# A change to a kernel

A Trainium2 kernel in raw Bass. Each change is traced through the code before it is run; then its result is given, and at the end why.

## The inputs

From the reference program:

~~~python
kernel_name = 'mk_adj_resnorm_d4_adj_r2_8c1f83'
~~~

The reference program's inputs, by name, type and shape:

~~~text
x: float32 [8, 1024, 128]
adj: float32 [8, 1024, 1024]
L0_gnn_Wq: float32 [128, 128]
L0_gnn_bq: float32 [128]
L0_gnn_Wk: float32 [128, 128]
L0_gnn_Wv: float32 [128, 128]
L0_gnn_bv: float32 [128]
L1_gnn_W: float32 [128, 128]
L1_gnn_b: float32 [128]
L2_gnn_W: float32 [128, 128]
L2_gnn_a: float32 [4, 64]
L3_gnn_B: float32 [128, 128]
~~~

## The kernel

This version passes the check below. Parts that the changes do not touch are left out, as marked.

~~~python
from contextlib import ExitStack
import concourse.bass as bass
from concourse import mybir
F32 = mybir.dt.float32
F16 = mybir.dt.float16
BF16 = mybir.dt.bfloat16
ALU = mybir.AluOpType
ACT = mybir.ActivationFunctionType
AX_X = mybir.AxisListType.X
P = 128
EPS = 1e-5
NEG = 10000.0
STEEP = 1e20
SLOPE1 = 0.01
SLOPE2 = 0.2
STEPS = 4
LOWEST = -3.0e38
TO_EIGHTS = 1.5 * 2.0 ** 26
class Graph:
    def __init__(self, base):
        self.base = base
        self.parity = base % 2
    def before(self, n=1):
        return Graph(self.base - n)
    def count(self, per, k=0):
        return self.base * per + k
    def count_own(self, per, k):
        return (self.base // 2) * per + k
def gnn_kernel(nc, x, adj, Wq, bq, Wk, WvT, bv, W1T, b1, W2, a2, B3, out):
    NB, N, D = x.shape
    T = N // P
    H = a2.shape[0]
    DH = D // H
    SCALE = float(D) ** -0.5
    VW = 2 * DH + 2
    HW = DH + 1
# ... lines 37 to 40 left out
    sj_dram = nc.dram_tensor("sj_rows", (H, N), F32).ap()
# ... lines 42 to 50 left out
    ORDER = {
# ... lines 52 to 56 left out
    STEP_TILES = {"full": every_tile, "last": [(h, t) for h, t in every_tile if t % 4 != 3]}
    ROWS = {"full": [0, 1, 2, 3], "last": [1, 2, 3]}
    assert H == 4
    PIECES = {"full": [slice(0, H // 2), slice(H // 2, H)], "last": [slice(h, h + 1) for h in range(H)]}
    NP = len(PIECES["full"])
    SPLIT_BY_DVE = {"full": 0, "last": 1}
    PACE = [0, 2, 2, 3, 3, 2, 2, 3]
    SLOTS = 3
    assert len(ORDER["full"]) % SLOTS == 0
    SHIFT = {"first": -len(ORDER["first"]) % SLOTS, "full": 0, "last": 0}
    OLDER = ("x2T", "wh", "sj", "mask", "c", "out3")
    ctx = ExitStack()
    with ctx:
        def sb(name, shape, dt):
            return ctx.enter_context(nc.sbuf_tensor(name, shape, dt))
        def sem(name):
            return ctx.enter_context(nc.semaphore(name))
        adjs = [sb(f"adj{p}", [P, T, N], F16) for p in range(2)]
        adjTs = [sb(f"adjT{p}", [P, T, N], F16) for p in range(2)]
        maskb = sb("maskb", [P, T, N], F16)
        cmat = sb("cmat", [P, 2, T, N], F16)
        C_OF = [cmat[:, 0, :, :], cmat[:, 1, :, :], maskb[:, :, :], cmat[:, 0, :, :]]
        C_LAST = [cmat[:, 0, :, :], cmat[:, 1, :, :], adjTs[NB % 2][:, :, :], maskb[:, :, :]]
        def values_in(buffer):
            return buffer.rearrange("p t n -> p (t n)")[:, 0:2 * T * H * VW].bitcast(F32)\
                .rearrange("p (t h c) -> p t h c", h=H, c=VW)
        VALS = {"full": values_in(cmat[:, 1, :, :]), "last": values_in(adjs[NB % 2][:, :, :])}
        probs = sb("probs", [P, 2, 2, 512], F32)
        msum = probs[:, :, :, :].rearrange("p a b c -> p (a b c)")[:, 0:T * H * HW]\
            .rearrange("p (t c) -> p t c", t=T)
        x0 = sb("x0", [P, T, D], F32)
        x1 = sb("x1", [P, T, D], F32)
        x2 = sb("x2", [P, T, D], F32)
        x3 = sb("x3", [P, T, D], F32)
        parts1 = sb("parts1", [P, 3, T, D], BF16)
        xT = sb("xT", [P, N], F32)
        qT = sb("qT", [P, N], F32)
        x2T = sb("x2T", [P, N], F32)
        agg1T, agg3T = qT, x2T
        vparts = sb("vparts", [P, T, H, 3, VW], BF16)
        flat = vparts[:, :, :, :, :].rearrange("p t h s c -> p (t h s c)")
        flat1 = parts1[:, :, :, :].rearrange("p s t d -> p (s t d)")
        qb, xb = flat1[:, 0:N], flat1[:, N:2 * N]
        parts3 = flat[:, 0:3 * N].rearrange("p (s t d) -> p s t d", s=3, d=D)
        vv = sb("vv", [P, T, D + 1], F32)
        wh = sb("wh", [P, T, D + 2 * H], F32)
        sjrow = sb("sjrow", [P, 2, N], F32)
        steps = sb("steps", [P, STEPS, N], BF16)
        sjbuf = sb("sjbuf", [P, N], F32)
        abc = sjbuf[:, 0:2 * D].rearrange("p (h s d) -> p h s d", h=H, s=2)
        sjT = sjbuf[0:H, :]
        num = sb("num", [P, T, HW], F32)
        num2 = sb("num2", [P, T, HW], F32)
        gatout = sb("gatout", [P, T, DH], F32)
        rest = sb("rest", [P, 4 * D], F32)
        identf = sb("identf", [P, P], F32)
        ident16 = sb("ident16", [P, P], F16)
        wq_s = sb("wq_s", [P, D], F32)
        wk_s = sb("wk_s", [P, D], F32)
        wqk = sb("wqk", [P, D], F32)
        wv_s = sb("wv_s", [P, D], F32)
        w1_s = sb("w1_s", [P, D], F32)
        b3_s = sb("b3_s", [P, D], F32)
# ... lines 120 to 144 left out
        ring = [ctx.enter_context(nc.psum_tensor(f"ring{s}", [P, 2, 512], F32)) for s in range(SLOTS)]
        Z = ctx.enter_context(nc.psum_tensor("Z", [P, 2, 512], F32))
        qk_in = sem("qk_in")
        wv_in = sem("wv_in")
        bv_in = sem("bv_in")
        heads_in = sem("heads_in")
        late_in = sem("late_in")
        x_in = sem("x_in")
        turned = [sem(f"adj_turned{p}") for p in range(2)]
        adj_in = [[sem(f"adj_in{p}_half{k}") for k in range(2)] for p in range(2)]
        stored = sem("stored")
        ident_made = sem("ident_made")
        dve_init = sem("dve_init")
        pool_init = sem("pool_init")
        act_init = sem("act_init")
        wqk_full = sem("wqk_full")
        full = {n: sem(f"{n}_full") for n in
                ("xT", "q", "v", "s", "st", "agg1", "out1", "x2T", "wh", "sj", "mask", "c", "agg3", "out3")}
        read = {n: sem(f"{n}_read") for n in full if n != "out3"}
        PER = {"xT": 1, "q": 1, "v": 1, "s": T, "st": T, "agg1": 2, "out1": 2,
# ... lines 165 to 184 left out
        split1 = sem("split1")
        split3 = sem("split3")
# ... lines 187 to 208 left out
        diag_added = sem("diag_added")
        block = ctx.enter_context(nc.Block())
        def slot(kind, name, k):
            return ring[(ORDER[kind].index((name, k)) + SHIFT[kind]) % SLOTS]
        def quarters(slot_):
            return slot_[:, :, :].rearrange("p b (a c) -> p (b a) c", a=2)
        def whole(slot_):
            return slot_[:, :, :].rearrange("p b c -> p (b c)")
        def by_tile(slot_):
            return whole(slot_).rearrange("p (t c) -> p t c", c=P)
        def rows_in(kind, o, h):
            return o.count(32, 16 * sum(1 for row in ROWS[kind] if row % 2 == h % 2 and row <= h))
        def diagonal_blocks(buffer):
            flat_ = buffer[:, :, :].rearrange("p t n -> p (t n)")
            return bass.AP(tensor=flat_.tensor, offset=flat_.offset, ap=[list(flat_.ap[0]), [N + P, T], [1, P]])
        def program(step):
            step("first", Graph(0))
            for n in range(1, NB):
                step("full", Graph(n))
            step("last", Graph(NB))
        @block.sync
        def _(sp):
            def load(dst, src, loaded):
                sp.dma_start(dst, src).then_inc(loaded, 16)
            def on_all_partitions(row, n):
                return row.rearrange("(a d) -> a d", a=1).broadcast_to([P, n])
            load(wq_s[:, :], Wq, qk_in)
            load(wk_s[:, :], Wk, qk_in)
            load(bqcol[:, 0:1], bq.rearrange("(p a) -> p a", a=1), qk_in)
            load(wv_s[:, :], WvT, wv_in)
            load(bv_s[:, :], on_all_partitions(bv, D), bv_in)
            load(wext[:, 0:D], W2, heads_in)
            load(sjbuf[:, 0:2 * D],
                 a2.rearrange("(a h) c -> a (h c)", a=1).broadcast_to([P, 2 * D]), heads_in)
            load(w1_s[:, :], W1T, late_in)
            load(b1_s[:, :], on_all_partitions(b1, D), late_in)
            load(b3_s[:, :], B3, late_in)
            def number(g):
                return g.base
            def spread_sj(o):
                sp.wait_ge(read["sj"], o.count(1, 1))
                sp.dma_start(sj_dram, sjT).then_inc(sj_kept, 16)
                sp.wait_ge(sj_kept, o.count(16, 16))
            def fetch_sj(kind, o, h):
                if h >= 2:
                    sp.wait_ge(step_made, o.count(H * T, sum(1 for tile in STEP_TILES[kind] if tile[0] < h - 1)))
                    if kind == "last":
                        sp.wait_ge(c_made, o.count(H * T, (h - 1) * T))
                sp.dma_start(sjrow[:, h % 2, :], sj_dram[h:h + 1, :].broadcast_to([P, N])).then_inc(sj_in[h % 2], 16)
            def store(g):
                for k in range(2):
                    ts = slice(4 * k, 4 * k + 4)
                    sp.wait_ge(normed[3], g.count(2, k + 1))
                    sp.dma_start(out_v[number(g)][:, ts, :], x3[:, ts, :]).then_inc(stored, 16)
            def turn_adj(g):
                if g.base >= 2:
                    sp.wait_ge(read["agg3"], g.before(2).count(2, 2))
                for t in range(T):
                    if t % 4 == 0:
                        sp.wait_ge(adj_in[g.parity][t // 4], g.count_own(16, 16))
                    sp.dma_start_transpose(adjTs[g.parity][:, :, t * P:(t + 1) * P], adjs[g.parity][:, t, :])\
                        .then_inc(turned[g.parity], 16)
            def step(kind, g):
                o = g.before()
                if kind != "last":
                    turn_adj(g)
                if kind != "first":
                    spread_sj(o)
                    for h in ROWS[kind]:
                        if kind == "full" and h == 2 and (g.base > 1):
                            store(o.before())
                        fetch_sj(kind, o, h)
                if kind == "last":
                    store(o.before())
                if kind != "last" and (g.base < NB - 1):
                    sp.wait_ge(y_made[0], g.count(2, 2))
                    sp.dma_start(x0[:, :, :], x_v[number(Graph(g.base + 1))]).then_inc(x_in, 16)
            program(step)
            store(Graph(NB - 1))
            sp.wait_ge(stored, 32 * NB)
        @block.gpsimd
        def _(pool):
            def load_adj(g):
                n = g.base
                for k in range(2):
                    ts = slice(4 * k, 4 * k + 4)
                    pool.dma_start(adjs[g.parity][:, ts, :], adj_v[n][:, ts, :]).then_inc(adj_in[g.parity][k], 16)
            pool.memset(identf[:, :], 0.0).then_inc(ident_made, 1)
            pool.wait_ge(ident_made, 1)
            pool.affine_select(out=identf[:, :], in_=identf[:, :], compare_op=ALU.not_equal, fill=1.0,
                               base=0, pattern=[[-1, P]], channel_multiplier=1).then_inc(ident_made, 1)
            load_adj(Graph(0))
            load_adj(Graph(1))
# ... lines 302 to 306 left out
            def bias_x0(g):
                pool.wait_ge(full["xT"], g.count(1, 1))
                pool.tensor_tensor(x0[:, :, :], x0[:, :, :], bv_s[:, :].unsqueeze(1).broadcast_to([P, T, D]),
                                   ALU.add).then_inc(x0_biased, 1)
            def degree_of(g):
                if g.base == 0:
                    pool.wait_ge(rowsums, T)
                else:
                    pool.wait_ge(maskb_made, g.count(T, T))
                pool.nop(nofuse=True)
                pool.tensor_scalar(neighbours[:, :], rowacc[g.parity][:, :], NEG * N, 1.0 / NEG, ALU.add, ALU.mult)\
                    .then_inc(degrees, 1)
                pool.wait_ge(degrees, g.count(4, 1))
                pool.tensor_scalar(degree[:, :], neighbours[:, :], 1.0, None, ALU.add).then_inc(degrees, 1)
                pool.tensor_tensor(rrow[:, :], neighbours[:, :], powers[:, :, 1], ALU.pow).then_inc(degrees, 1)
                pool.wait_ge(degrees, g.count(4, 2))
                pool.tensor_tensor(dcol[g.parity][:, :], degree[:, :], powers[:, :, 0], ALU.pow).then_inc(degrees, 1)
# ... lines 324 to 337 left out
            def norm_apply(layer, g, xn, k):
                ts = slice(4 * k, 4 * k + 4)
                pool.tensor_tensor(xn[:, ts, :], xn[:, ts, :], meanvar[:, layer, ts, 1:2].broadcast_to([P, 4, D]),
                                   ALU.subtract).then_inc(centred, 1)
                pool.wait_ge(centred, g.count(2, k + 1))
                pool.tensor_tensor(xn[:, ts, :], xn[:, ts, :], rstd[:, layer, ts].unsqueeze(2).broadcast_to([P, 4, D]),
                                   ALU.mult).then_inc(normed[layer], 1)
            def values_of(kind, o, n):
                vals, hs = VALS[kind], PIECES[kind][n]
                if n == 0:
                    pool.wait_ge(ex_made, o.count(1, 1))
                    pool.nop(nofuse=True)
                    for m in range(2):
                        pool.tensor_copy(vals[:, :, :, m * HW + DH], ex[:, m, :, :]).then_inc(vals_made, 1)
                heads = wh[:, :, 0:D].rearrange("p t (h d) -> p t h d", h=H)
                for m in range(2):
                    at = m * HW
                    pool.tensor_tensor(vals[:, :, hs, at:at + DH], heads[:, :, hs, :],
                                       ex[:, m, :, hs].unsqueeze(3).broadcast_to([P, T, hs.stop - hs.start, DH]),
                                       ALU.mult).then_inc(vals_made, 1)
            def take_off(kind, o, n, minus, into, part_made, made):
                hs = PIECES[kind][n]
                v = VALS[kind][:, :, hs, :]
                pool.wait_ge(part_made, o.count(NP, n + 1 - SPLIT_BY_DVE[kind]))
                pool.tensor_tensor(v if into is None else vparts[:, :, hs, into, :], v, vparts[:, :, hs, minus, :],
                                   ALU.subtract).then_inc(made, 1)
            def split_values(kind, o):
                pieces = len(PIECES[kind])
# ... lines 366 to 369 left out
                        rstd_of(3, o.before())
                    if 1 + SPLIT_BY_DVE[kind] <= n < pieces + 1:
                        take_off(kind, o, n - 1, 0, None, high_made, rest_made)
                    if n >= 2 + SPLIT_BY_DVE[kind]:
                        take_off(kind, o, n - 2, 1, 2, middle_made, low_made)
            def add_diagonal(g):
                pool.wait_ge(full["agg1"], g.count(2, 2))
                blocks = diagonal_blocks(adjTs[g.parity])
                pool.tensor_tensor(blocks, blocks, ident16[:, :].unsqueeze(1).broadcast_to([P, T, P]), ALU.add)\
                    .then_inc(diag_added, 1)
            def step(kind, g):
                o = g.before()
                if kind != "last":
                    bias_x0(g)
                if kind != "first":
                    split_values(kind, o)
                    if kind == "last":
                        rstd_of(3, o.before())
                if kind != "last":
                    rstd_of(0, g)
                if kind != "first":
                    add_diagonal(o)
                    rstd_of(2, o)
                    if o.base < NB - 2:
                        pool.wait_ge(full["mask"], o.count(2, 2))
                        pool.wait_ge(c_made, o.count(H * T, H * T))
                        load_adj(Graph(o.base + 2))
                if kind != "last":
                    degree_of(g)
                if kind != "first":
                    for k in range(2):
                        pool.wait_ge(split3, o.count(10, 5 * k + 1))
                        norm_apply(2, o, x3, k)
                if kind != "last":
                    for k in range(2):
                        rstd_of(1, g, [k])
            program(step)
            rstd_of(3, Graph(NB - 1))
        @block.scalar
        def _(act):
            act.dma_start(x0[:, :, :], x_v[0]).then_inc(x_in, 16)
            def take_query_weights():
                act.wait_ge(wqk_full, 1)
                act.activation(wqk[:, :], Z[:, 0, 0:D], ACT.Copy)
                act.activation(bqcol[:, 1:2], Z[:, 1, 0:1], ACT.Copy, scale=SCALE).then_inc(act_init, 1)
                act.wait_ge(act_init, 1)
            def sum_row(t):
                if t >= STEPS:
                    act.wait_ge(rowsums, t - STEPS + 1)
                act.activation(steps[:, t % STEPS, :], adjs[0][:, t, :], ACT.Copy, bias=-NEG, scale=NEG,
                               accum_out=rowacc[0][:, t:t + 1]).then_inc(rowsums, 1)
            def take(kind, g, name, k, dst, src):
                act.wait_ge(full[name], g.count(PER[name], k + 1))
                return act.activation(dst, src, ACT.Copy)
            def make_maskb(g, tiles):
                for t in tiles:
                    if t % 4 == 0:
                        act.wait_ge(full["st"], g.before().count(T, t + 4))
                    if t == 0 and (g.base > 1):
                        act.wait_ge(full["c"], g.before().count(2 * H, -2))
                        act.wait_ge(degrees, g.before().count(4))
                    if t % 4 == 0:
                        act.wait_ge(adj_in[g.parity][t // 4], g.count_own(16, 16))
                    act.activation(maskb[:, t, :], adjs[g.parity][:, t, :], ACT.Copy, bias=-NEG, scale=NEG,
                                   accum_out=rowacc[g.parity][:, t:t + 1]).then_inc(maskb_made, 1)
            def take_sums(name, g, dst, halves=range(2)):
                for c in halves:
                    act.wait_ge(full[name], g.count(2, c + 1))
                    act.activation(dst[:, c * 512:(c + 1) * 512], Z[:, c, :], ACT.Copy).then_inc(read[name], 1)
            def take_group(kind, g, name, k):
                o = g.before()
                src = slot(kind, name, k)
                if name == "xT":
                    take(kind, g, name, k, xT[:, :], whole(src)).then_inc(read[name], 1)
                elif name == "q":
                    if kind == "first":
                        take_query_weights()
                    act.wait_ge(full["q"], g.count(1, 1))
                    act.activation(qT[:, :], whole(src), ACT.Identity, bias=bqcol[:, 1:2], scale=SCALE).then_inc(read["q"], 1)
                elif name == "v":
                    take(kind, g, name, k, vv[:, :, 0:D], by_tile(src)).then_inc(read[name], 1)
                elif name == "x2T":
                    take(kind, o, name, k, x2T[:, :], whole(src)).then_inc(read[name], 1)
                elif name == "wh":
                    take(kind, o, name, k, wh[:, 4 * k:4 * k + 4, :], quarters(src)[:, :, 0:D + 2 * H])\
                        .then_inc(read[name], 1)
                elif name == "sj":
                    if kind == "last":
                        act.wait_ge(sjb_full, 1)
                        act.activation(sjrow[:, 0, :], whole(Z), ACT.Copy).then_inc(sjb_read, 1)
                    take(kind, o, name, k, sjT, whole(src)[0:H, :]).then_inc(read[name], 1)
                    if kind == "last":
                        factors(o)
            def factors(o):
                act.wait_ge(exin_made, o.count(4, 4))
                act.activation(ex[:, :, :, :], exin[:, :, :, :], ACT.Exp).then_inc(ex_made, 1)
            def step_tile(kind, o, n):
                h, t = STEP_TILES[kind][n]
                if n >= STEPS:
                    was_h, was_t = STEP_TILES[kind][n - STEPS]
                    act.wait_ge(c_made, o.count(H * T, was_h * T + was_t + 1))
                if t == 0 and h in ROWS[kind]:
                    act.wait_ge(sj_in[h % 2], rows_in(kind, o, h))
                elif t == 0:
                    act.wait_ge(sjb_read, 1)
                act.activation(steps[:, n % STEPS, :], sjrow[:, h % 2, :], ACT.Relu, bias=steepsi[:, t, h:h + 1],
                               scale=STEEP).then_inc(step_made, 1)
            def exp_tile(kind, g, n):
                act.wait_ge(full["st"], g.count(T, n + 1))
                if g.base > 0 or n >= 2:
                    act.wait_ge(probs_used, g.count(T, n - 1))
                act.activation(probs[:, n % 2, :, :], slot(kind, "st", n)[:, :, :], ACT.Exp).then_inc(read["st"], 1)
            def step(kind, g):
                o = g.before()
                for name, k in {"first": first_opening, "full": opening, "last": heads_up}[kind]:
                    take_group(kind, g, name, k)
                made = 0
                if kind != "last":
                    for n in range(T):
                        exp_tile(kind, g, n)
                        if kind == "first":
                            if n < 4:
                                sum_row(2 * n)
                                sum_row(2 * n + 1)
                            else:
                                make_maskb(Graph(1), [n - 4])
                        if kind == "full":
                            if n == 0:
                                factors(o)
                            for n_step in range(made, made + PACE[n]):
                                step_tile(kind, o, n_step)
                            made += PACE[n]
                    if kind == "first":
                        make_maskb(Graph(1), range(4, T))
                if kind != "first":
                    for n in range(made, len(STEP_TILES[kind])):
                        step_tile(kind, o, n)
                if kind != "last":
                    take_sums("agg1", g, agg1T)
                for c in range(2):
                    if kind == "full" and (g.base < NB - 1):
                        make_maskb(Graph(g.base + 1), range(4 * c, 4 * c + 4))
                    if kind != "first":
                        take_sums("agg3", o, agg3T, [c])
            program(step)
        @block.vector
        def _(dve):
            dve.wait_ge(ident_made, 2)
            dve.tensor_copy(ident16[:, :], identf[:, :]).then_inc(dve_init, 1)
            def project_heads():
# ... lines 520 to 530 left out
            def make_first_maskb(half):
                dve.wait_ge(adj_in[0][half], 16)
                for t in range(4 * half, 4 * half + 4):
                    dve.tensor_scalar(maskb[:, t, :], adjs[0][:, t, :], NEG, -NEG, ALU.mult, ALU.add)\
                        .then_inc(maskb_made, 1)
            def guards(kind, g, tiles):
                for n in range(tiles.start, tiles.stop + 2):
                    if n < tiles.stop:
# ... lines 539 to 549 left out
            def row_maximum(kind, g, t):
                s = whole(slot(kind, "s", t))
                dve.wait_ge(full["s"], g.count(T, t + 1))
                dve.wait_ge(maskb_made, g.count(T, t + 1))
                dve.nop(nofuse=True)
                dve.tensor_tensor_reduce(out=s, in0=s, in1=maskb[:, t, :], scale=1.0, scalar=LOWEST,
                                         op0=ALU.add, op1=ALU.max, accum_out=smax[:, t:t + 1]).then_inc(read["s"], 1)
            def largest_si(o):
                si = wh[:, :, D:D + H]
                dve.wait_ge(read["wh"], o.count(2, 2))
                dve.tensor_reduce(mloc[:, :], si.rearrange("p t h -> p h t"), AX_X, ALU.max).then_inc(mloc_made, 1)
                dve.tensor_scalar(steepsi[:, :, :], si, STEEP, None, ALU.mult)
                dve.tensor_scalar(minussi[:, :, :], si, -1.0, None, ALU.mult).then_inc(minussi_made, 1)
            def top_si(kind, o):
                dve.wait_ge(mloc_turned, o.count(1, 1))
                dve.tensor_reduce(mtop[:, :], Z[0:H, 0, 0:P], AX_X, ALU.max).then_inc(mtop_made, 1)
# ... lines 566 to 587 left out
            def mins(kind, o, h, tiles=range(T)):
# ... lines 589 to 596 left out
                for t in tiles:
# ... lines 598 to 602 left out
                    else:
# ... lines 604 to 608 left out
                        dve.scalar_tensor_tensor(c_of[:, t, :], sjrow[:, h % 2, :], minussi[:, t, h:h + 1],
                                                 adjs[o.parity][:, t, :], ALU.is_ge, ALU.mult).then_inc(c_made, 1)
            def context(g, k):
                zq = quarters(Z)
# ... lines 613 to 622 left out
            def norm_stats(layer, g, xn, k):
                dve.wait_ge(y_made[layer], g.count(2, k + 1))
                dve.nop(nofuse=True)
                for t in range(4 * k, 4 * k + 4, 2):
                    ins = dve.bn_stats(meanvar[:, layer, t:t + 2, :].rearrange("p t c -> p (t c)"),
                                       xn[:, t:t + 2, :].rearrange("p t d -> p d t"))
                ins.then_inc(meanvar_made[layer], 1)
            def norm_apply(layer, g, xn, k):
                dve.wait_ge(rstd_made[layer], g.count(2, k + 1))
                for t in range(4 * k, 4 * k + 4):
                    ins = dve.tensor_scalar(xn[:, t, :], xn[:, t, :], meanvar[:, layer, t, 1:2], rstd[:, layer, t:t + 1],
                                            ALU.subtract, ALU.mult)
                ins.then_inc(normed[layer], 1)
            def split_half(parts, k, src, done, g, per, at):
                left = rest[:, :].rearrange("p (t d) -> p t d", d=D)
                ts = slice(4 * k, 4 * k + 4)
                dve.tensor_copy(parts[:, 0, ts, :], src).then_inc(done, 1)
                dve.wait_ge(done, g.count(per, at + 1))
                dve.tensor_tensor(left, src, parts[:, 0, ts, :], ALU.subtract).then_inc(done, 1)
                dve.wait_ge(done, g.count(per, at + 2))
                dve.tensor_copy(parts[:, 1, ts, :], left).then_inc(done, 1)
                dve.wait_ge(done, g.count(per, at + 3))
                dve.tensor_tensor(parts[:, 2, ts, :], left, parts[:, 1, ts, :], ALU.subtract).then_inc(done, 1)
            def split_x1(g, k):
                dve.wait_ge(normed[0], g.count(2, k + 1))
                split_half(parts1, k, x1[:, 4 * k:4 * k + 4, :], split1, g, 8, 4 * k)
            def split_x3(o, k):
                left = rest[:, :].rearrange("p (t d) -> p t d", d=D)
                dve.wait_ge(drstd_made, o.count(2, k + 1))
                if k == 1:
                    dve.wait_ge(split3, o.count(10, 5))
                for j in range(4):
                    t = 4 * k + j
                    ins = dve.tensor_scalar(left[:, j, :], x3[:, t, :], meanvar[:, 2, t, 1:2], drstd[:, t:t + 1],
                                            ALU.subtract, ALU.mult)
                ins.then_inc(split3, 1)
                dve.wait_ge(split3, o.count(10, 5 * k + 1))
                split_half(parts3, k, left, split3, o, 10, 5 * k + 1)
            def sums_of_masks(kind, o, k):
                dve.wait_ge(full["mask"], o.count(2, k + 1))
                if k == 0 and kind != "last":
                    dve.wait_ge(probs_used, o.count(T, 2 * T))
                dve.tensor_copy(msum[:, 4 * k:4 * k + 4, :], quarters(slot(kind, "mask", k))[:, :, 0:H * HW])\
                    .then_inc(read["mask"], 1)
            def combine(kind, o, h, ts=slice(0, T)):
                k, tiles, cols = ts.start // 4, ts.stop - ts.start, slice(h * DH, (h + 1) * DH)
                n = outs(h, k)
# ... lines 670 to 672 left out
                else:
                    dve.wait_ge(gat_made, o.count(H + 1, n))
                dve.wait_ge(full["c"], o.count(2 * H, 2 * h + ts.stop // 4))
                f = [ex[:, 2 + m, ts, h].unsqueeze(2).broadcast_to([P, tiles, HW]) for m in range(2)]
                dve.tensor_tensor(num[:, ts, :], msum[:, ts, h * HW:(h + 1) * HW], sums[:, :, HW:VW], ALU.subtract)\
                    .then_inc(num_made, 1)
                dve.tensor_tensor(num2[:, ts, :], sums[:, :, 0:HW], f[0], ALU.mult).then_inc(read["c"], tiles // 4)
                dve.wait_ge(num_made, o.count(3 * (H + 1), 3 * n + 1))
                dve.tensor_tensor(num[:, ts, :], num[:, ts, :], f[1], ALU.mult).then_inc(num_made, 1)
                dve.wait_ge(num_made, o.count(3 * (H + 1), 3 * n + 2))
                dve.wait_ge(read["c"], o.count(2 * H, 2 * h + ts.stop // 4))
                dve.tensor_tensor(num[:, ts, :], num[:, ts, :], num2[:, ts, :], ALU.add).then_inc(num_made, 1)
                dve.wait_ge(num_made, o.count(3 * (H + 1), 3 * n + 3))
                dve.reciprocal(rgat[:, ts], num[:, ts, DH]).then_inc(rgat_made, 1)
                dve.wait_ge(rgat_made, o.count(H + 1, n + 1))
                dve.tensor_tensor(gatout[:, ts, :], num[:, ts, 0:DH], rgat[:, ts].unsqueeze(2).broadcast_to([P, tiles, DH]),
# ... lines 689 to 695 left out
            def outs(h, k):
                return h + k
            def layer1_out(kind, g, k):
                s = by_tile(slot(kind, "out1", k))
# ... lines 700 to 714 left out
                s = by_tile(slot(kind, "out3", k))
# ... lines 716 to 845 left out
        def _(pe):
            pe.wait_ge(ident_made, 2)
            def query_weights():
                pe.wait_ge(qk_in, 48)
                pe.matmul(Z[:, 0, 0:D], wq_s[:, :], wk_s[:, :], start=True, stop=True)
                pe.matmul(Z[:, 1, 0:1], wk_s[:, :], bqcol[:, 0:1], start=True, stop=True).then_inc(wqk_full, 1)
                pe.wait_ge(act_init, 1)
            def claim(kind, g, name, k):
                n = ORDER[kind].index((name, k))
                if n >= SLOTS:
                    (was, j), of = ORDER[kind][n - SLOTS], g
                elif kind == "first":
                    return slot(kind, name, k)
                elif g.base == 1:
                    (was, j), of = ORDER["first"][n - SLOTS], g.before()
                else:
                    (was, j), of = ORDER["full"][n - SLOTS], g.before()
                if was in OLDER:
                    of = of.before()
                if was == "out3":
                    pe.wait_ge(y_made[3], of.count(2, j + 1))
                else:
                    pe.wait_ge(read[was], of.count(PER[was], 2 * (j + 1) if was == "c" else j + 1))
                return slot(kind, name, k)
            def transposes(kind, g, h, name, src):
                s = whole(claim(kind, h, name, 0))
                for t in range(T):
                    last = pe.transpose(s[:, t * P:(t + 1) * P], src[:, t, :], identf[:, :])
                last.then_inc(full[name], 1)
# ... lines 875 to 936 left out
            def spread_largest(kind, o):
                pe.wait_ge(mtop_made, o.count(1, 1))
                pe.matmul(Z[:, 1, 0:H], mtop[:, 0:1].broadcast_to([H, P]), identf[0:H, 0:H], start=True, stop=True)\
                    .then_inc(mall_full, 1)
# ... lines 941 to 976 left out
            def mask_sums(kind, g, k):
                o = g.before()
                s = quarters(claim(kind, g, "mask", k))
                if k == 0:
                    pe.wait_ge(low_made, o.count(NP, len(PIECES[kind]) - SPLIT_BY_DVE[kind]))
                for j in range(4):
                    jt = 4 * k + j
# ... lines 984 to 1001 left out
                            pe.wait_ge(c_made, o.count(H * T, h * T + t + 1))
                        for part in range(3):
                            last = pe.matmul(s[:, jt, 0:VW], c_of[:, t, jt * P:(jt + 1) * P], vparts[:, t, h, part, :],
                                             start=t == 0 and part == 0, stop=t == T - 1 and part == 2)
                    if jt % 4 == 3:
                        last.then_inc(full["c"], 1)
            def aggregate(kind, g, of, agg, out, parts, mat, second_half, aggT, weights, inside=None):
                alone = kind == "last" or (kind == "first" and agg == "agg1")
                for n in range(2 * T):
                    c, t = ((n // 4) % 2, n % 4 + 4 * (n // 8)) if alone else (n // T, n % T)
                    if c == 0 and t == 4:
                        pe.wait_ge(*second_half)
                    for part in range(3):
                        last = pe.matmul(Z[:, c, :], parts[:, part, t, :], mat[:, t, c * 512:(c + 1) * 512],
                                         start=t == 0 and part == 0, stop=t == T - 1 and part == 2)
                    if t == T - 1:
                        last.then_inc(full[agg], 1)
                    if c == 0 and t == 1 and inside:
                        inside()
                    if c == 1 and t == (6 if alone else 3):
                        times_weights(kind, g, of, agg, out, aggT, weights, 0)
            def times_weights(kind, g, of, agg, out, aggT, weights, k):
                s = by_tile(claim(kind, g, out, k))
                pe.wait_ge(read[agg], of.count(2, k + 1))
                for j in range(4):
                    t = 4 * k + j
                    last = pe.matmul(s[:, j, :], aggT[:, t * P:(t + 1) * P], weights[:, :], start=True, stop=True)
                last.then_inc(full[out], 1)
            def layer1(kind, g):
                pe.wait_ge(split1, g.count(8, 4))
                pe.wait_ge(y_made[0], g.count(2, 2))
                pe.wait_ge(turned[g.parity], g.count_own(16 * T, 16 * T))
                aggregate(kind, g, g, "agg1", "out1", parts1, adjTs[g.parity], (split1, g.count(8, 8)), agg1T, w1_s)
            def finish_layer1(kind, g):
                times_weights(kind, g, g, "agg1", "out1", agg1T, w1_s, 1)
            def layer3(kind, g):
                o = g.before()
                pe.wait_ge(split3, o.count(10, 5))
                pe.wait_ge(diag_added, o.count(1, 1))
                if kind == "last":
                    pe.wait_ge(mall_read, o.count(1, 1))
                aggregate(kind, g, o, "agg3", "out3", parts3, adjTs[o.parity], (split3, o.count(10, 10)), agg3T, b3_s,
                          None if kind == "last" else lambda: finish_layer1(kind, g))
                times_weights(kind, g, o, "agg3", "out3", agg3T, b3_s, 1)
            def step(kind, g):
                for name, k in {"first": first_opening, "full": opening, "last": heads_up}[kind]:
                    group(kind, g, name, k)
                if kind != "last":
                    for n in range(T):
                        scores(kind, g, n)
                        if kind == "full" and n == 0:
                            turn_largest(kind, g.before())
                        if between_scores[n]:
                            group(kind, g, *between_scores[n])
                        if kind == "full" and n == 0:
                            spread_largest(kind, g.before())
                        if n >= 1:
                            context(kind, g, n - 1)
                    context(kind, g, T - 1)
                if kind == "last":
                    turn_largest(kind, g.before())
                    spread_largest(kind, g.before())
                if kind == "first":
                    pe.wait_ge(late_in, 48)
                else:
                    for name, k in ORDER[kind]:
                        if name == "mask":
                            mask_sums(kind, g, k)
                        elif name == "c":
                            head_sums(kind, g, k)
                if kind != "last":
                    layer1(kind, g)
                if kind == "first":
                    finish_layer1(kind, g)
                    pe.wait_ge(dve_init, 5)
                else:
                    layer3(kind, g)
            def group(kind, g, name, k):
                if name in ("xT", "q", "v"):
                    project(kind, g, name)
                elif name == "s":
                    guard_scores(kind, g, k)
                else:
                    head_inputs(kind, g, name, k)
            program(step)
_INS = ['x', 'adj', 'Wq', 'bq', 'Wk', 'WvT', 'bv', 'W1T', 'b1', 'W2', 'a2', 'B3']
def kernel(**inputs):
# ... lines 1089 to 1102 left out
    for name in _INS:
        a = _np.ascontiguousarray(given[name])
        arrays[f"in_{name}_dram"] = a
        args.append(nc.dram_tensor(f"in_{name}_dram", a.shape, _mybir.dt.from_np(a.dtype), kind="ExternalInput").ap())
    shape = tuple(inputs['x'].shape)
    args.append(nc.dram_tensor("out_0_dram", shape, _mybir.dt.float32, kind="ExternalOutput").ap())
# ... lines 1109 to 1112 left out
~~~

## The check

Each version is built for the chip and then run in the instruction-level simulator with its race detector on. The run must end, and the outputs must be finite and agree with the reference within bounds. A version can fail by a data race, a semaphore race, a deadlock, NaN or inf, wrong values, a read of memory that it has not written, or a refusal by the build. The simulator fills memory that was never written with NaN and refuses most reads of bytes that still belong to an earlier tile.

## Change 1, to the kernel above

~~~diff
--- before.py
+++ after.py
@@ -2,6 +2,7 @@
 import concourse.bass as bass
 from concourse import mybir
 F32 = mybir.dt.float32
+F32R = mybir.dt.float32r
 F16 = mybir.dt.float16
 BF16 = mybir.dt.bfloat16
 ALU = mybir.AluOpType
@@ -72,11 +73,17 @@
         def sem(name):
             return ctx.enter_context(nc.semaphore(name))
         adjs = [sb(f"adj{p}", [P, T, N], F16) for p in range(2)]
-        adjTs = [sb(f"adjT{p}", [P, T, N], F16) for p in range(2)]
+        adjT = sb("adjT", [P, T, N], F16)
+        wide_low = sb("wide_low", [P, T // 2, N], F32R)
+        def sharing(name, shape, dt):
+            with nc.sbuf_tensor(name, shape, dt) as tensor:
+                return tensor
         maskb = sb("maskb", [P, T, N], F16)
+        wide_high = sharing("wide_high", [P, T // 2, N], F32R)
         cmat = sb("cmat", [P, 2, T, N], F16)
+        adjT_of_older = cmat[:, 1, :, :]
         C_OF = [cmat[:, 0, :, :], cmat[:, 1, :, :], maskb[:, :, :], cmat[:, 0, :, :]]
-        C_LAST = [cmat[:, 0, :, :], cmat[:, 1, :, :], adjTs[NB % 2][:, :, :], maskb[:, :, :]]
+        C_LAST = [cmat[:, 0, :, :], cmat[:, 1, :, :], adjT[:, :, :], maskb[:, :, :]]
         def values_in(buffer):
             return buffer.rearrange("p t n -> p (t n)")[:, 0:2 * T * H * VW].bitcast(F32)\
                 .rearrange("p (t h c) -> p t h c", h=H, c=VW)
@@ -88,26 +95,26 @@
         x1 = sb("x1", [P, T, D], F32)
         x2 = sb("x2", [P, T, D], F32)
         x3 = sb("x3", [P, T, D], F32)
-        parts1 = sb("parts1", [P, 3, T, D], BF16)
+        parts1 = sharing("parts1", [P, 2, T, D], F32R)
+        qxb = sb("qxb", [P, 4, N], BF16)
+        qb, xb = qxb[:, 0, :], qxb[:, 1, :]
         xT = sb("xT", [P, N], F32)
         qT = sb("qT", [P, N], F32)
         x2T = sb("x2T", [P, N], F32)
         agg1T, agg3T = qT, x2T
+        parts3 = sharing("parts3", [P, 2, T, D], F32R)
         vparts = sb("vparts", [P, T, H, 3, VW], BF16)
-        flat = vparts[:, :, :, :, :].rearrange("p t h s c -> p (t h s c)")
-        flat1 = parts1[:, :, :, :].rearrange("p s t d -> p (s t d)")
-        qb, xb = flat1[:, 0:N], flat1[:, N:2 * N]
-        parts3 = flat[:, 0:3 * N].rearrange("p (s t d) -> p s t d", s=3, d=D)
         vv = sb("vv", [P, T, D + 1], F32)
         wh = sb("wh", [P, T, D + 2 * H], F32)
         sjrow = sb("sjrow", [P, 2, N], F32)
         steps = sb("steps", [P, STEPS, N], BF16)
-        sjbuf = sb("sjbuf", [P, N], F32)
+        small = sb("small", [P, N], F32)
+        sjbuf = small
         abc = sjbuf[:, 0:2 * D].rearrange("p (h s d) -> p h s d", h=H, s=2)
         sjT = sjbuf[0:H, :]
-        num = sb("num", [P, T, HW], F32)
-        num2 = sb("num2", [P, T, HW], F32)
-        gatout = sb("gatout", [P, T, DH], F32)
+        num = small[:, 0:T * HW].rearrange("p (t c) -> p t c", c=HW)
+        num2 = small[:, T * HW:2 * T * HW].rearrange("p (t c) -> p t c", c=HW)
+        gatout = small[:, 2 * T * HW:2 * T * HW + T * DH].rearrange("p (t c) -> p t c", c=DH)
         rest = sb("rest", [P, 4 * D], F32)
         identf = sb("identf", [P, P], F32)
         ident16 = sb("ident16", [P, P], F16)
@@ -150,7 +157,10 @@
         heads_in = sem("heads_in")
         late_in = sem("late_in")
         x_in = sem("x_in")
-        turned = [sem(f"adj_turned{p}") for p in range(2)]
+        turned = sem("adj_turned")
+        turned_older = sem("adj_turned_older")
+        widened = {n: sem(f"{n}_widened") for n in ("agg1", "agg3")}
+        wide_used = sem("wide_used")
         adj_in = [[sem(f"adj_in{p}_half{k}") for k in range(2)] for p in range(2)]
         stored = sem("stored")
         ident_made = sem("ident_made")
@@ -218,8 +228,13 @@
             return whole(slot_).rearrange("p (t c) -> p t c", c=P)
         def rows_in(kind, o, h):
             return o.count(32, 16 * sum(1 for row in ROWS[kind] if row % 2 == h % 2 and row <= h))
+        def wide(t):
+            return wide_low[:, t, :] if t < T // 2 else wide_high[:, t - T // 2, :]
+        def uses_until(agg, g, t):
+            n = max(0, 2 * g.base - 1) if agg == "agg1" else min(2 * g.base + 2, 2 * NB - 1)
+            return (T - 1) * (n - 1) + t + 1
         def diagonal_blocks(buffer):
-            flat_ = buffer[:, :, :].rearrange("p t n -> p (t n)")
+            flat_ = buffer.rearrange("p t n -> p (t n)")
             return bass.AP(tensor=flat_.tensor, offset=flat_.offset, ap=[list(flat_.ap[0]), [N + P, T], [1, P]])
         def program(step):
             step("first", Graph(0))
@@ -261,13 +276,17 @@
                     sp.wait_ge(normed[3], g.count(2, k + 1))
                     sp.dma_start(out_v[number(g)][:, ts, :], x3[:, ts, :]).then_inc(stored, 16)
             def turn_adj(g):
-                if g.base >= 2:
-                    sp.wait_ge(read["agg3"], g.before(2).count(2, 2))
+                if g.base > 0:
+                    sp.wait_ge(widened["agg1"], g.count(T))
                 for t in range(T):
                     if t % 4 == 0:
                         sp.wait_ge(adj_in[g.parity][t // 4], g.count_own(16, 16))
-                    sp.dma_start_transpose(adjTs[g.parity][:, :, t * P:(t + 1) * P], adjs[g.parity][:, t, :])\
-                        .then_inc(turned[g.parity], 16)
+                    sp.dma_start_transpose(adjT[:, :, t * P:(t + 1) * P], adjs[g.parity][:, t, :]).then_inc(turned, 16)
+            def turn_older(o):
+                sp.wait_ge(full["c"], o.count(2 * H, 4))
+                for t in range(T):
+                    sp.dma_start_transpose(adjT_of_older[:, :, t * P:(t + 1) * P], adjs[o.parity][:, t, :])\
+                        .then_inc(turned_older, 16)
             def step(kind, g):
                 o = g.before()
                 if kind != "last":
@@ -283,6 +302,8 @@
                 if kind != "last" and (g.base < NB - 1):
                     sp.wait_ge(y_made[0], g.count(2, 2))
                     sp.dma_start(x0[:, :, :], x_v[number(Graph(g.base + 1))]).then_inc(x_in, 16)
+                if kind != "first":
+                    turn_older(o)
             program(step)
             store(Graph(NB - 1))
             sp.wait_ge(stored, 32 * NB)
@@ -373,8 +394,8 @@
                     if n >= 2 + SPLIT_BY_DVE[kind]:
                         take_off(kind, o, n - 2, 1, 2, middle_made, low_made)
             def add_diagonal(g):
-                pool.wait_ge(full["agg1"], g.count(2, 2))
-                blocks = diagonal_blocks(adjTs[g.parity])
+                pool.wait_ge(turned_older, g.count(16 * T, 16 * T))
+                blocks = diagonal_blocks(adjT_of_older)
                 pool.tensor_tensor(blocks, blocks, ident16[:, :].unsqueeze(1).broadcast_to([P, T, P]), ALU.add)\
                     .then_inc(diag_added, 1)
             def step(kind, g):
@@ -398,7 +419,7 @@
                     degree_of(g)
                 if kind != "first":
                     for k in range(2):
-                        pool.wait_ge(split3, o.count(10, 5 * k + 1))
+                        pool.wait_ge(split3, o.count(6, 3 * k + 1))
                         norm_apply(2, o, x3, k)
                 if kind != "last":
                     for k in range(2):
@@ -436,6 +457,20 @@
                 for c in halves:
                     act.wait_ge(full[name], g.count(2, c + 1))
                     act.activation(dst[:, c * 512:(c + 1) * 512], Z[:, c, :], ACT.Copy).then_inc(read[name], 1)
+            def widen(kind, g, agg, tiles):
+                for t in tiles:
+                    if agg == "agg1" and t == 0:
+                        act.wait_ge(turned, g.count(16 * T, 16 * T))
+                    if agg == "agg3" and t == 0:
+                        act.wait_ge(diag_added, g.count(1, 1))
+                    if t < T - 1 and (agg == "agg3" or g.base > 0):
+                        act.wait_ge(wide_used, uses_until(agg, g, t))
+                    if t == T // 2 and kind == "full" and agg == "agg1":
+                        act.wait_ge(full["c"], g.before().count(2 * H, 2 * H))
+                    if t == T // 2 and kind == "last":
+                        act.wait_ge(full["c"], g.count(2 * H, 2))
+                    src = adjT[:, t, :] if agg == "agg1" else adjT_of_older[:, t, :]
+                    act.activation(wide(t), src, ACT.Copy).then_inc(widened[agg], 1)
             def take_group(kind, g, name, k):
                 o = g.before()
                 src = slot(kind, name, k)
@@ -483,6 +518,8 @@
                 o = g.before()
                 for name, k in {"first": first_opening, "full": opening, "last": heads_up}[kind]:
                     take_group(kind, g, name, k)
+                if kind == "full" and g.base > 1:
+                    make_maskb(g, range(4, T))
                 made = 0
                 if kind != "last":
                     for n in range(T):
@@ -499,18 +536,24 @@
                             for n_step in range(made, made + PACE[n]):
                                 step_tile(kind, o, n_step)
                             made += PACE[n]
-                    if kind == "first":
-                        make_maskb(Graph(1), range(4, T))
-                if kind != "first":
-                    for n in range(made, len(STEP_TILES[kind])):
-                        step_tile(kind, o, n)
-                if kind != "last":
+                if kind == "first":
+                    widen(kind, g, "agg1", range(T))
                     take_sums("agg1", g, agg1T)
-                for c in range(2):
-                    if kind == "full" and (g.base < NB - 1):
-                        make_maskb(Graph(g.base + 1), range(4 * c, 4 * c + 4))
-                    if kind != "first":
-                        take_sums("agg3", o, agg3T, [c])
+                    make_maskb(Graph(1), range(4, T))
+                    return
+                for n in range(made, len(STEP_TILES[kind])):
+                    step_tile(kind, o, n)
+                if kind == "full":
+                    widen(kind, g, "agg1", range(T))
+                    take_sums("agg1", g, agg1T, [0])
+                    widen(kind, o, "agg3", [0])
+                    take_sums("agg1", g, agg1T, [1])
+                    widen(kind, o, "agg3", range(1, T))
+                else:
+                    widen(kind, o, "agg3", range(T))
+                take_sums("agg3", o, agg3T)
+                if kind == "full" and g.base < NB - 1:
+                    make_maskb(Graph(g.base + 1), range(0, 4))
             program(step)
         @block.vector
         def _(dve):
@@ -634,30 +677,25 @@
                                             ALU.subtract, ALU.mult)
                 ins.then_inc(normed[layer], 1)
             def split_half(parts, k, src, done, g, per, at):
-                left = rest[:, :].rearrange("p (t d) -> p t d", d=D)
                 ts = slice(4 * k, 4 * k + 4)
                 dve.tensor_copy(parts[:, 0, ts, :], src).then_inc(done, 1)
                 dve.wait_ge(done, g.count(per, at + 1))
-                dve.tensor_tensor(left, src, parts[:, 0, ts, :], ALU.subtract).then_inc(done, 1)
-                dve.wait_ge(done, g.count(per, at + 2))
-                dve.tensor_copy(parts[:, 1, ts, :], left).then_inc(done, 1)
-                dve.wait_ge(done, g.count(per, at + 3))
-                dve.tensor_tensor(parts[:, 2, ts, :], left, parts[:, 1, ts, :], ALU.subtract).then_inc(done, 1)
+                dve.tensor_tensor(parts[:, 1, ts, :], src, parts[:, 0, ts, :].bitcast(F32), ALU.subtract).then_inc(done, 1)
             def split_x1(g, k):
                 dve.wait_ge(normed[0], g.count(2, k + 1))
-                split_half(parts1, k, x1[:, 4 * k:4 * k + 4, :], split1, g, 8, 4 * k)
+                split_half(parts1, k, x1[:, 4 * k:4 * k + 4, :], split1, g, 4, 2 * k)
             def split_x3(o, k):
                 left = rest[:, :].rearrange("p (t d) -> p t d", d=D)
                 dve.wait_ge(drstd_made, o.count(2, k + 1))
                 if k == 1:
-                    dve.wait_ge(split3, o.count(10, 5))
+                    dve.wait_ge(split3, o.count(6, 3))
                 for j in range(4):
                     t = 4 * k + j
                     ins = dve.tensor_scalar(left[:, j, :], x3[:, t, :], meanvar[:, 2, t, 1:2], drstd[:, t:t + 1],
                                             ALU.subtract, ALU.mult)
                 ins.then_inc(split3, 1)
-                dve.wait_ge(split3, o.count(10, 5 * k + 1))
-                split_half(parts3, k, left, split3, o, 10, 5 * k + 1)
+                dve.wait_ge(split3, o.count(6, 3 * k + 1))
+                split_half(parts3, k, left, split3, o, 6, 3 * k + 1)
             def sums_of_masks(kind, o, k):
                 dve.wait_ge(full["mask"], o.count(2, k + 1))
                 if k == 0 and kind != "last":
@@ -1005,20 +1043,24 @@
                                              start=t == 0 and part == 0, stop=t == T - 1 and part == 2)
                     if jt % 4 == 3:
                         last.then_inc(full["c"], 1)
-            def aggregate(kind, g, of, agg, out, parts, mat, second_half, aggT, weights, inside=None):
-                alone = kind == "last" or (kind == "first" and agg == "agg1")
-                for n in range(2 * T):
-                    c, t = ((n // 4) % 2, n % 4 + 4 * (n // 8)) if alone else (n // T, n % T)
-                    if c == 0 and t == 4:
+            def aggregate(kind, g, of, agg, out, parts, second_half, aggT, weights, inside=None):
+                early = [(c, t) for t in range(T // 2) for c in range(2)]
+                late = [(c, t) for c in range(2) for t in range(T // 2, T)]
+                for c, t in early + late:
+                    if c == 0:
+                        pe.wait_ge(widened[agg], of.count(T, t + 1))
+                    if c == 0 and t == T // 2:
                         pe.wait_ge(*second_half)
-                    for part in range(3):
-                        last = pe.matmul(Z[:, c, :], parts[:, part, t, :], mat[:, t, c * 512:(c + 1) * 512],
-                                         start=t == 0 and part == 0, stop=t == T - 1 and part == 2)
+                    for part in range(2):
+                        last = pe.matmul(Z[:, c, :], parts[:, part, t, :], wide(t)[:, c * 512:(c + 1) * 512],
+                                         start=t == 0 and part == 0, stop=t == T - 1 and part == 1)
                     if t == T - 1:
                         last.then_inc(full[agg], 1)
+                    elif c == 1:
+                        last.then_inc(wide_used, 1)
                     if c == 0 and t == 1 and inside:
                         inside()
-                    if c == 1 and t == (6 if alone else 3):
+                    if c == 1 and t == T - 2:
                         times_weights(kind, g, of, agg, out, aggT, weights, 0)
             def times_weights(kind, g, of, agg, out, aggT, weights, k):
                 s = by_tile(claim(kind, g, out, k))
@@ -1028,19 +1070,17 @@
                     last = pe.matmul(s[:, j, :], aggT[:, t * P:(t + 1) * P], weights[:, :], start=True, stop=True)
                 last.then_inc(full[out], 1)
             def layer1(kind, g):
-                pe.wait_ge(split1, g.count(8, 4))
+                pe.wait_ge(split1, g.count(4, 2))
                 pe.wait_ge(y_made[0], g.count(2, 2))
-                pe.wait_ge(turned[g.parity], g.count_own(16 * T, 16 * T))
-                aggregate(kind, g, g, "agg1", "out1", parts1, adjTs[g.parity], (split1, g.count(8, 8)), agg1T, w1_s)
+                aggregate(kind, g, g, "agg1", "out1", parts1, (split1, g.count(4, 4)), agg1T, w1_s)
             def finish_layer1(kind, g):
                 times_weights(kind, g, g, "agg1", "out1", agg1T, w1_s, 1)
             def layer3(kind, g):
                 o = g.before()
-                pe.wait_ge(split3, o.count(10, 5))
-                pe.wait_ge(diag_added, o.count(1, 1))
+                pe.wait_ge(split3, o.count(6, 3))
                 if kind == "last":
                     pe.wait_ge(mall_read, o.count(1, 1))
-                aggregate(kind, g, o, "agg3", "out3", parts3, adjTs[o.parity], (split3, o.count(10, 10)), agg3T, b3_s,
+                aggregate(kind, g, o, "agg3", "out3", parts3, (split3, o.count(6, 6)), agg3T, b3_s,
                           None if kind == "last" else lambda: finish_layer1(kind, g))
                 times_weights(kind, g, o, "agg3", "out3", agg3T, b3_s, 1)
             def step(kind, g):
~~~

### Trace

1. Hunks in order.
 - `F32R` is added.
 - Two `adjTs` become one `adjT`. `wide_low` is new. `wide_high` is allocated and freed before `cmat`. `adjT_of_older` is `cmat[:, 1]`, and `C_LAST[2]` is `adjT`.
 - `parts1` shares bytes with `qxb`, and `parts3` with `vparts`, both as two F32R parts. `num`, `num2`, `gatout` and `sjbuf` share `small`.
 - Semaphores `turned`, `turned_older`, `widened`, `wide_used`; helpers `wide` and `uses_until`.
 - SP: `turn_adj` has a new wait, and `turn_older` is added. Pool: `add_diagonal` waits on `turned_older`; split3 has 6 per graph.
 - ACT: `widen`; `make_maskb` is moved; `take_sums` is interleaved with `widen`.
 - DVE: two-part split. PE: `aggregate` has a new (c, t) order and waits, with two parts.

2. Space and shapes, with T=8, N=1024, D=128 and H=4. Removed: one 16384-byte `adjT`, 6144 for `parts1`, and 3136 for `num`, `num2` and `gatout`. Added: 16384 for `wide_low` and 8192 for `qxb`. The net is -1088 bytes. `wide_high` (4·1024·4 = 16384) covers exactly `cmat[:, 0]`. `parts1` (8192) equals `qxb`, and `parts3` (8192) fits inside the 12672 bytes of `vparts`. `small` needs 264+264+256 = 784 of 1024 columns. Space holds.

3. Operands. Both matmul inputs are F32R with N=512, one bank of `Z`. The producers write F32R themselves (`act.activation(wide(t), ...)`, `tensor_copy(parts[:, 0, ...])`). Part 1 is `src` minus the rounded part 0, read through `.bitcast(F32)`. The Trainium skill does not give the width of fp32r, but the second part carries the rounding remainder. No illegal memory is touched: Pool stays out of PSUM.

4. Can `turn_adj` overwrite `adjT` too early? For g=1 it waits for `widened["agg1"]` at 8, which is every tile of graph 0; for g=2, at 16. ACT raises these after reading `adjT`. `turned` reaches 128 per graph, and the next graph's increments begin only after those widens, so `g.count(16 * T, 16 * T)` is unambiguous.

5. Can `turn_older` land on live data? It waits for `full["c"]` at `o.count(8, 4)`, so heads 0 and 1 are done and head 1's `cmat[:, 1]` has been consumed. It reads `adjs[o.parity]`. The reload of that buffer is in Pool after `add_diagonal(o)`, which waits for `turned_older` at 128 per graph. The next `VALS["full"]` write waits for `ex_made`, which ACT raises after the older widens in its in-order stream. This place is ordered.

6. `wide_high` against `cmat[:, 0]`. Full, agg1, t=4 waits for `full["c"]` at `g.before().count(8, 8)`, so all four heads are finished. In the last step the call is `widen(kind, o, "agg3", ...)`, so `g.count(2 * H, 2)` is (NB-1)·8+2: head 0 is done, and this value is reachable. It is not the NB·8+2 that would never come.

7. `wide_used`. Each aggregate raises it on c=1 for t=0..6, that is 7 times. Uses are indexed agg1(0)=0, agg1(1)=1, agg3(0)=2, agg1(2)=3, agg3(1)=4, and the last agg3 is 2·NB-1. `uses_until("agg3", Graph(0), t)` has n=2, so it asks for 7+t+1, which is agg1(1)'s use of tile t. Tile 7 is skipped, but ACT has by then waited for `full` of the previous aggregate at 2 inside `take_sums`. The counts agree.

8. Mask tiles. For g≥2, tiles 0..3 are made at the end of step g-1 and tiles 4..7 at the start of step g; graph 1 gets all eight in the first step. Each is made once. What `opening` contains is left out, so whether a late tile could stall it is not visible.

9. `Z` in the full step: is each bank emptied before it is restarted? Take g=1. PE runs `layer1`, i.e. `aggregate` for agg1: (0,0),(1,0)…(0,3),(1,3), then c=0 t=4..7, then c=1 t=4..7. At (1,6) `times_weights(..., 0)` waits for `read["agg1"]` at `of.count(2, 1)`, so bank `Z[:, 0]` has been read. (1,7) then raises `full["agg1"]` to its second value.

10. Next PE enters `layer3`. It waits for `split3` at `o.count(6, 3)` and calls `aggregate` with `inside` set to `finish_layer1`. The order is again `early = [(c, t) for t in range(T // 2) for c in range(2)]`.
 - (0,0): waits for `widened["agg3"]` at 1, then writes `Z[:, 0]`. Step 9 covers that bank.
 - (1,0): `if c == 0` is false, so no wait at all. It issues `pe.matmul(Z[:, 1, :], ..., start=True)`.
 - (0,1): only after this matmul pair does `if c == 0 and t == 1 and inside: inside()` run. That call holds the wait for `read["agg1"]` at `of.count(2, 2)`.

11. Could (0,0)'s wait imply that `Z[:, 1]` has been read? ACT's order is `take_sums("agg1", g, agg1T, [0])`, `widen(kind, o, "agg3", [0])`, `take_sums("agg1", g, agg1T, [1])`, then `widen(kind, o, "agg3", range(1, T))`. The first `widened["agg3"]` increment comes before the copy out of `Z[:, 1]`. Only the second increment follows it, and PE asks for that at (0,1), one matmul pair too late. `split3` at 3 is raised by DVE's split of x3, not by this copy.

12. The removed order closed this: in a full step the old `c, t` was `(n // T, n % T)`, so all eight c=0 tiles, with `inside()` at t=1, preceded the first c=1 write. The new interleave moves the c=1 write in front of the wait. The old alternating order was used only when `alone`, which excluded the full-step layer 3.

13. What happens at run time: ACT's 512-column copy out of `Z[:, 1]` comes after widening tile 0 and waits only for `full["agg1"]`, while PE, once past (0,0)'s wait for that same widening, does two N=512 matmuls and then restarts `Z[:, 1]`. The Trainium skill, PSUM page, says TensorE writing and ScalarE reading one bank and quadrant together is a collision that the hardware does not arbitrate. No semaphore orders the pair on any schedule.

14. Remaining places. `num` now shares `small` with `sjT`. DVE's order of combine against the spread DMA is in lines left out, so nothing is concluded there. No cyclic wait appears in the printed lines: PE's (0,1) needs ACT's second copy, which needs `full["agg1"]` at 2, already raised.

15. Weighing: the unordered pair on `Z[:, 1]` is present in every full step, first at g=1, and rests only on printed lines. Nothing earlier in the printed code fails. The forecast is a data race between PE's agg3 matmul (1,0) and ACT's copy of agg1's second half.

Verdict before the run: it fails with a data race (chance of passing: 5 in 100).

### Result

The version failed with a data race.

~~~text
PsumBankConflict: PSUM bank conflict (core 0): Activation READ(Z) and the earlier PE WRITE(Z) both use PSUM bank 7, partitions 0-31, and nothing orders them: the earlier instruction is PE instruction #1418 and engine Activation is only synchronized with PE instructions through #1414.
Prior Instruction I-6873 :  PE Matmult out=[dt.float32@Z_set+512:[[1024, 128], [1, 512]]] in=[dt.float32r@wide_low_set+512:[[4096, 128], [1, 512]], dt.float32r@parts3_set+1024:[[2048, 128], [1, 128]]] start_tensor_calc=False stop_tensor_calc=False tile_size=(128, 128) tile_position=(0, 0)  update:S[wide_used]++1
Current Instruction I-1228 : ACT Activation wait:S[agg1_full]>=4 out=[dt.float32@qT_set+512:[[1024, 128], [1, 512]]] in=[dt.float32@Z_set+512:[[1024, 128], [1, 512]], 0, 1, 0] func=ActivationFunctionType.Copy  update:S[agg1_read]++1
~~~

## Trying a fix

Steps 10 and 11 found this: PE #1418, reading `parts3_set+1024` and raising `wide_used`, is matmul (1,0); I-1228 is ACT's copy at `agg1_full` 4. The repair must make PE wait for that copy before (1,0): call `inside()` after (0,0).

~~~diff
--- before.py
+++ after.py
@@ -1059,5 +1059,5 @@
                     elif c == 1:
                         last.then_inc(wide_used, 1)
-                    if c == 0 and t == 1 and inside:
+                    if c == 0 and t == 0 and inside:
                         inside()
                     if c == 1 and t == T - 2:
~~~

`inside()` now waits for `read["agg1"]` at `of.count(2, 2)` before `Z[:, 1]` is restarted. ACT's second copy needs only `full["agg1"]`, already raised, so no cycle arises there; the claim of the `out1` slot keeps its order. Counts and space are unchanged. The remaining risk is a second fault in left-out guards over `small`, `cmat` or the late mask tiles, which the first one may have hidden. Chance of passing: 77 in 100.

The patched version passed the check.

The pass confirms that `inside()` after (0,0) orders the read before (1,0): a cure. It gives up running (1,0) ahead of that wait, and (1,0) and (0,1) ahead of the `out1` claim and its four matmuls. "ACT's second copy needs only `full["agg1"]`" is too narrow: tile 0's widening precedes it, which (0,0) already awaited. The left-out guards were not tested singly, and the patched version was not run on a chip.

## Why change 1 failed

A bank may be written again only after another engine's earlier read of the same quadrants is done. By the PSUM page of the Trainium skill, a TensorE write and a ScalarE read of one bank and quadrant at once collide without arbitration: the chip raises an error and a colliding read mostly gets wrong data; a late copy would also read agg3's sums as agg1's (not run). Before the change, `inside()` preceded every c=1 write of a full step's layer 3.

The trace in hindsight. The forecast was right, and steps 9 to 11 decided it.

Steps 8 and 14 touched left-out lines and concluded nothing from them. The patched version keeps the `small` sharing and the moved mask tiles, so those doubts close as far as the check goes.

To carry over. When a loop over accumulator banks is reordered, find the wait that frees each bank from its previous reader and check that it still comes before the first new write to the quadrants of the bank that the reader uses. The wait may be hidden in a callback such as `inside()`.
